# A change to a kernel

A Trainium2 kernel in raw Bass. Each change is traced through the code before it is run; then its result is given, and at the end why.

## The inputs

From the reference program:

~~~python
kernel_name = 'mk_xattn_ffn_d1_seqx_r2_16bc8c'
~~~

The reference program's inputs, by name, type and shape:

~~~text
x: float32 [4, 1024, 1024]
ctx_2048: float32 [4, 1024, 1024]
L0_ffn_pweight: float32 [1024, 1024, 4]
L0_ffn_nweight: float32 [1024, 1024, 4]
L0_ffn_exps: float32 [4]
L0_ffn_bexps: float32 [4]
L0_ffn_mask_weight: float32 [4]
L0_ffn_scale: float32 [1]
L0_ffn_pbias: float32 [1024, 4]
L0_ffn_nbias: float32 [1024, 4]
L0_ffn_biasscale: float32 [1]
~~~

## The kernel

This version passes the check below.

~~~python
import math
from contextlib import ExitStack
import concourse.bass as bass
from concourse import mybir
ALU = mybir.AluOpType
ACT = mybir.ActivationFunctionType
AX_X = mybir.AxisListType.X
F32 = mybir.dt.float32
F16 = mybir.dt.float16
BF16 = mybir.dt.bfloat16
P = 128
B, SEQ, DM = 4, 1024, 1024
NT = SEQ // P
TILES = B * NT
H, D = 16, 64
KT_N = DM // P
NBITS = 4
EPS = 1e-5
SCALE = D ** -0.5
P_SCALE = 1024.0
MASKED = -1e30
ROUND = 1.5 * 2 ** 23
GROUP = 4
GROUPS = H // GROUP
HPJ = [4, 4, 2, 2, 1, 1, 1, 1]
HEAD_STRIDE = [128, 256, 512, 512, 1024, 1024, 1024, 1024]
V_PLACES, K_PLACES = 10, 9
WCH = 256
NWCH = DM // WCH
CHUNKS = 32
PAIRS = 4
class Job:
    def __init__(self, n, t, q, chunk0):
        self.n, self.t, self.q = n, t, q
        self.i = t % NT
        self.heads = HPJ[self.i]
        self.head0 = q * self.heads
        self.keys = (self.i + 1) * P
        self.par = n % 2
        blocks = self.heads * (self.i + 1)
        count = -(-blocks // 4)
        size = -(-blocks // count)
        self.chunks = [(chunk0 + c, range(size * c, min(size * c + size, blocks))) for c in range(count)]
        self.group = GROUPS * t + self.head0 // GROUP
        self.opens_group = self.head0 % GROUP == 0
        self.closes_group = (self.head0 + self.heads) % GROUP == 0
JOBS, FIRST = [], []
for _t in range(TILES):
    FIRST.append(len(JOBS))
    for _q in range(H // HPJ[_t % NT]):
        JOBS.append(Job(len(JOBS), _t, _q, JOBS[-1].chunks[-1][0] + 1 if JOBS else 0))
FIRST.append(len(JOBS))
LAST_OF_GROUP = [j.n for j in JOBS if j.closes_group]
def steps(t):
    return FIRST[t + 1] - FIRST[t]
def batch_end(t):
    return FIRST[(t // NT + 1) * NT]
def linear_plan(t):
    n = steps(t) if t < TILES else 0
    if t < 5:
        return []
    if t < 8:
        return [(t - 5, 0, n)]
    if t == 8:
        return [(3, 0, n // 2), (4, n // 2, n // 2)]
    return [(t - 4, 0, n)]
def y_plan(t):
    if t < 4:
        return []
    if t < 7:
        return [(t - 4, False)]
    if t == 7:
        return [(3, False), (4, True)]
    return [(t - 3, False)]
TAIL = TILES - 4
MATMULS = 2 * 3 * KT_N
def matmuls_at(t, s):
    out = []
    for k, s0, n in linear_plan(t):
        if s0 <= s < s0 + n:
            out.append((k, MATMULS * (s - s0) // n, MATMULS * (s - s0 + 1) // n))
    return out
def c_step(t):
    return max(1, steps(t) // 8)
def stats_step(t):
    return max(1, steps(t) // 5)
def q_step(t):
    return {4: 2, 8: 3, 16: 6}[steps(t)]
def y_stats_step(t, late):
    return {4: 2, 8: 4, 16: 12 if late else 8}[steps(t)]
def y_step(t, late):
    return {4: 3, 8: 6, 16: 14 if late else 11}[steps(t)]
def weight_step(t, s):
    if t > 4 or (t == 4 and s >= CHUNKS + 2 - 24):
        return None
    return (0, 4, 8, 16, 24)[t] + s
def reached(eng, s, value):
    if value > 0:
        eng.wait_ge(s, value)
def build(nc, x, ctx_in, pweight, nweight, exps, bexps, mask_weight, scale, pbias, nbias, biasscale, out):
    x_t = x.rearrange("b (i p) d -> (b i) p d", p=P)
    c_t = ctx_in.rearrange("b (i p) d -> (b i) p d", p=P)
    out_t = out.rearrange("b (i p) d -> (b i) p d", p=P)
    pw_t = pweight.rearrange("(o p) (c k) n -> o c p (k n)", p=P, k=WCH)
    nw_t = nweight.rearrange("(o p) (c k) n -> o c p (k n)", p=P, k=WCH)
    with ExitStack() as stack:
        def sb(name, shape, dt):
            return stack.enter_context(nc.sbuf_tensor(name, shape, dt))
        def sem(name):
            return stack.enter_context(nc.semaphore(name))
        wt = sb("wt", [P, 2, KT_N, DM], F16)
        v16 = sb("v16", [P, V_PLACES, H, 2 * D], F16)
        kt16 = sb("kt16", [P, K_PLACES, H, P], F16)
        ring = sb("ring", [P, NT, DM], F32)
        cin = sb("cin", [P, DM], F32)
        norm32 = sb("norm32", [P, DM], F32)
        q16 = sb("q16", [P, H, 2 * D], F16)
        qt = sb("qt", [P, 2, H, P], F16)
        qs = sb("qs", [P, 2, H, P], F16)
        p32 = sb("p32", [P, 2, 8 * P], F32)
        pt_hi = sb("pt_hi", [P, 2, 8 * P], F16)
        pt_lo = sb("pt_lo", [P, 2, 8 * P], F16)
        osb = sb("osb", [P, 2, GROUP, 2 * D], F32)
        att = sb("att", [P, GROUP, D], F32)
        y16 = sb("y16", [P, 2, KT_N, P], F16)
        yt = sb("yt", [P, 2, 2 * KT_N, P], F16)
        bias_row = sb("bias_row", [P, DM], F32)
        id32 = sb("id32", [P, P], F32)
        idb = sb("idb", [P, P], BF16)
        maskb = sb("maskb", [P, P], BF16)
        half_neg = sb("half_neg", [P, 1], F32)
        mx = sb("mx", [P, 2, GROUP], F32)
        rowsum = sb("rowsum", [P, 2, H], F32)
        rinv = sb("rinv", [P, 2, GROUP], F32)
        stats = sb("stats", [P, 2, 12], F32)
        mv = sb("mv", [P, 2, 2], F32)
        rstd = sb("rstd", [P, 2, 3], F32)
        small = sb("small", [P, 18], F32)
        bvec = sb("bvec", [P, 8], F32)
        def as_f32(m, place):
            return m[:, place].rearrange("p h c -> p (h c)").bitcast(F32)
        pairs = [(as_f32(v16, 8), as_f32(v16, 9)), (as_f32(v16, 7), as_f32(kt16, 8)),
                 (as_f32(kt16, 7), as_f32(kt16, 6)), (as_f32(yt, 0), as_f32(yt, 1))]
        w32 = ring[:, 7, :]
        ones32 = y16[:, 0, 0:2, :].bitcast(F32).rearrange("p a b -> p (a b)")
        bits = y16[:, 1, 0, :].bitcast(F32).rearrange("p (a n) -> p a n", a=2)
        bdiag = norm32[:, :].rearrange("p (j q) -> p j q", j=8)
        coef = small[:, 14:18]
        slot = stack.enter_context(nc.psum_tensor("slot", [P, 2, 1024], F32))
        ptb = stack.enter_context(nc.psum_tensor("ptb", [P, 2, 512], F32))
        oacc = stack.enter_context(nc.psum_tensor("oacc", [P, GROUP, 2 * D], F32))
        ffnb = stack.enter_context(nc.psum_tensor("ffnb", [P, 512], F32))
        x_in = [sem(f"x_in{r}") for r in range(4)]
        c_in = sem("c_in")
        q_in = [sem(f"q_in{r}") for r in range(2)]
        qs_in = [sem(f"qs_in{r}") for r in range(2)]
        k_in = [sem(f"k_in{r}") for r in range(2)]
        y_in = [sem(f"y_in{r}") for r in range(2)]
        w_in = [sem(f"w_in{r}") for r in range(PAIRS)]
        wt_in = sem("wt_in")
        out_done = [sem(f"out_done{r}") for r in range(4)]
        small_in = sem("small_in")
        s_done, mx_ready, p_done = sem("s_done"), sem("mx_ready"), sem("p_done")
        t_done, hi_done, lo_done, pv_done = sem("t_done"), sem("hi_done"), sem("lo_done"), sem("pv_done")
        osb_done, osb_added = sem("osb_done"), sem("osb_added")
        rinv_ready, att_ready, x1_ready = sem("rinv_ready"), sem("att_ready"), sem("x1_ready")
        q_stats, q_mv, q_rs, q_norm, q_hi, q_lo = (sem("q_" + n) for n in ("stats", "mv", "rs", "norm", "hi", "lo"))
        y_stats, y_mv, y_rs, y_norm, y_hi, y_lo = (sem("y_" + n) for n in ("stats", "mv", "rs", "norm", "hi", "lo"))
        c_hi, c_lo = sem("c_hi"), sem("c_lo")
        bias_added, ffn_done, res_done = sem("bias_added"), sem("ffn_done"), sem("res_done")
        th_ready, d_ready, w_mul, w_sum, w_hi, w_lo = (
            sem("w_" + n) for n in ("tanh", "diff", "mul", "sum", "hi", "lo"))
        pool_const, coef_tanh, coef_step, bias_step = (
            sem(n) for n in ("pool_const", "coef_tanh", "coef_step", "bias_step"))
        bias_summed, bias_out = sem("bias_summed"), sem("bias_out")
        block = stack.enter_context(nc.Block())
        @block.sync
        def _(sp):
            def load_x(t):
                if t >= NT:
                    sp.wait_ge(out_done[(t - NT) % 4], 16 * ((t - NT) // 4 + 1))
                elif t == 7:
                    sp.wait_ge(w_lo, KT_N)
                sp.dma_start(ring[:, t % NT, :], x_t[t]).then_inc(x_in[t % 4], 16)
            def load_c(t):
                reached(sp, c_lo, t)
                sp.dma_start(cin[:, :], c_t[t]).then_inc(c_in, 16)
            def load_w(w):
                reached(sp, w_sum, w - PAIRS + 1)
                sp.dma_start(pairs[w % PAIRS][0], pw_t[w // NWCH, w % NWCH]).then_inc(w_in[w % PAIRS], 16)
                sp.dma_start(pairs[w % PAIRS][1], nw_t[w // NWCH, w % NWCH]).then_inc(w_in[w % PAIRS], 16)
            def turn_k(t):
                sp.wait_ge(c_lo, t + 1)
                if t >= K_PLACES:
                    sp.wait_ge(s_done, batch_end(t - K_PLACES))
                elif t >= 6:
                    sp.wait_ge(w_sum, CHUNKS)
                sp.dma_start_transpose(kt16[:, t % K_PLACES], v16[:, t % V_PLACES]).then_inc(k_in[t % 2], 16)
            def turn_q(t):
                sp.wait_ge(q_lo, t + 1)
                if t >= 2:
                    sp.wait_ge(s_done, FIRST[t - 1])
                sp.dma_start_transpose(qt[:, t % 2], q16[:, :, :]).then_inc(q_in[t % 2], 16)
            def swap_q(t):
                sp.wait_ge(q_in[t % 2], 16 * (t // 2 + 1))
                sp.dma_start(qs[0:D, t % 2], qt[D:P, t % 2]).then_inc(qs_in[t % 2], 16)
                sp.dma_start(qs[D:P, t % 2], qt[0:D, t % 2]).then_inc(qs_in[t % 2], 16)
            def turn_y(k):
                sp.wait_ge(y_lo, k + 1)
                if k < 2:
                    sp.wait_ge(w_sum, CHUNKS)
                else:
                    sp.wait_ge(ffn_done, 2 * (k - 2) + 2)
                sp.dma_start_transpose(yt[:, k % 2], y16[:, :, :, :].rearrange("p a k c -> p (a k) c")
                                       ).then_inc(y_in[k % 2], 16)
            def turn_w(o):
                sp.wait_ge(w_lo, o + 1)
                dst = wt[:, :, :, o * P:(o + 1) * P].rearrange("p a k c -> p (a k) c")
                sp.dma_start_transpose(dst, y16[:, :, :, :].rearrange("p a k c -> p (a k) c")).then_inc(wt_in, 16)
            def store(k):
                sp.wait_ge(res_done, 2 * k + 2)
                sp.dma_start(out_t[k], ring[:, k % NT, :]).then_inc(out_done[k % 4], 16)
            for at, src in ((0, exps), (4, bexps), (8, mask_weight), (12, scale), (13, biasscale)):
                n = src.shape[0]
                sp.dma_start(small[:, at:at + n], src.rearrange("(a n) -> a n", a=1).to_broadcast([P, n])
                             ).then_inc(small_in, 16)
            for k, src in enumerate((pbias, nbias)):
                sp.dma_start(bits[:, k, :], src.rearrange("(p j) n -> p (j n)", p=P)).then_inc(small_in, 16)
            load_x(0)
            load_c(0)
            load_x(1)
            load_w(0)
            load_x(2)
            load_w(1)
            turn_k(0)
            load_c(1)
            turn_q(0)
            swap_q(0)
            load_w(2)
            turn_k(1)
            load_c(2)
            turn_q(1)
            load_w(3)
            for t in range(TILES):
                n = steps(t)
                for s in range(n):
                    if s == 0:
                        if t >= 6:
                            for k, _, _ in linear_plan(t - 1)[-1:]:
                                store(k)
                        if t + 1 < TILES:
                            swap_q(t + 1)
                        ahead = {5: 7, 6: 8, 7: 9, 8: 10}.get(t, t + 3)
                        if t != 4 and ahead < TILES:
                            load_x(ahead)
                    if t == 8 and s == 3:
                        store(3)
                        load_x(11)
                    w = weight_step(t, s)
                    if w is not None:
                        if w >= 1 and w + 3 < CHUNKS:
                            load_w(w + 3)
                        if w >= 5 and w % NWCH == 1:
                            turn_w((w - 5) // NWCH)
                    if s == c_step(t) and t + 3 < TILES:
                        load_c(t + 3)
                    for k, late in y_plan(t):
                        if s == y_step(t, late):
                            turn_y(k)
                    if s == n - 1 and t + 2 < TILES:
                        turn_k(t + 2)
                        turn_q(t + 2)
            for k in range(TAIL - 1, TILES):
                store(k)
                if k + 2 >= TILES - 3 and k + 2 < TILES:
                    turn_y(k + 2)
            for r in range(4):
                sp.wait_ge(out_done[r], 16 * TILES // 4)
        @block.tensor
        def _(pe):
            def scores(j):
                i, t = j.i, j.t
                if j.n == 0:
                    pe.wait_ge(bias_out, 2)
                reached(pe, p_done, j.n - 1)
                if j.q == 0:
                    pe.wait_ge(qs_in[t % 2], 32 * (t // 2 + 1))
                    pe.wait_ge(k_in[t % 2], 16 * (t // 2 + 1))
                place0 = t - i
                for hh in range(j.heads):
                    h, base = j.head0 + hh, hh * HEAD_STRIDE[i]
                    first = 0
                    while first <= i:
                        place = (place0 + first) % K_PLACES
                        end = min(i + 1, first // 4 * 4 + 4, first + K_PLACES - place)
                        dst = slot[:, j.par, base + first * P:base + end * P]
                        keys = kt16[:, place:place + end - first, h, :]
                        pe.matmul(dst, qt[:, t % 2, h, :], keys, start=True, stop=False, skip_group_check=True)
                        last = pe.matmul(dst, qs[:, t % 2, h, :], keys, start=False, stop=end <= i,
                                         skip_group_check=True)
                        first = end
                    last = pe.matmul(slot[:, j.par, base + i * P:base + (i + 1) * P], idb[:, :], maskb[:, :],
                                     start=False, stop=True, skip_group_check=True)
                last.then_inc(s_done, 1)
            def transpose_p(j):
                pe.wait_ge(p_done, j.n + 1)
                for c, blocks in j.chunks:
                    reached(pe, lo_done, c - 1)
                    for at, k in enumerate(blocks):
                        last = pe.transpose(ptb[:, c % 2, at * P:(at + 1) * P], p32[:, j.par, k * P:(k + 1) * P],
                                            id32[:, :])
                    last.then_inc(t_done, 1)
            def values(j):
                if j.opens_group:
                    reached(pe, osb_done, j.group)
                pe.wait_ge(lo_done, j.chunks[-1][0] + 1)
                for hh in range(j.heads):
                    h = j.head0 + hh
                    for blk in range(j.i + 1):
                        k = hh * (j.i + 1) + blk
                        cols = slice(k * P, (k + 1) * P)
                        v = v16[:, (j.t - j.i + blk) % V_PLACES, h]
                        pe.matmul(oacc[:, h % GROUP, :], pt_hi[:, j.par, cols], v,
                                  start=blk == 0, stop=False, skip_group_check=True)
                        last = pe.matmul(oacc[:, h % GROUP, 0:D], pt_lo[:, j.par, cols], v[:, 0:D],
                                         start=False, stop=blk == j.i, skip_group_check=True)
                last.then_inc(pv_done, 1)
            def linear(k, m0, m1, spare=None):
                for m in range(m0, m1):
                    half, r = divmod(m, 3 * KT_N)
                    term, kk = divmod(r, KT_N)
                    a, c = ((0, 0), (1, 0), (0, 1))[term]
                    if m == 0:
                        pe.wait_ge(y_in[k % 2], 16 * (k // 2 + 1))
                        if k == 0:
                            pe.wait_ge(wt_in, 16 * KT_N)
                    dst = ffnb[:, :] if spare is None or half == 0 else spare
                    if r == 0 and (spare is None or k > TAIL or half == 0):
                        reached(pe, res_done, 2 * k + half - (k > TAIL))
                    last = pe.matmul(dst, yt[:, k % 2, a * KT_N + kk, :], wt[:, c, kk, half * 512:half * 512 + 512],
                                     start=r == 0, stop=r == 3 * KT_N - 1)
                    if r == 3 * KT_N - 1:
                        last.then_inc(ffn_done, 1)
            pe.wait_ge(pool_const, 9)
            pe.wait_ge(bias_step, 18)
            for j in range(8):
                last = pe.matmul(slot[:, 0, j * P:(j + 1) * P], ones32[:, :], bdiag[:, j, :], start=True, stop=True)
            last.then_inc(bias_summed, 1)
            scores(JOBS[0])
            scores(JOBS[1])
            for j in JOBS:
                if j.n + 2 < len(JOBS):
                    scores(JOBS[j.n + 2])
                if j.n > 0:
                    values(JOBS[j.n - 1])
                transpose_p(j)
                for k, m0, m1 in matmuls_at(j.t, j.q):
                    linear(k, m0, m1)
            values(JOBS[-1])
            pe.wait_ge(p_done, len(JOBS))
            for k in range(TAIL, TILES):
                linear(k, 0, MATMULS, slot[:, 0, 0:512])
        @block.scalar
        def _(act):
            def exponentials(j):
                act.wait_ge(mx_ready, j.n + 1)
                for hh in range(j.heads):
                    base = hh * HEAD_STRIDE[j.i]
                    last = nc.scalar.activation(
                        p32[:, j.par, hh * j.keys:(hh + 1) * j.keys], slot[:, j.par, base:base + j.keys],
                        ACT.Exp, bias=mx[:, j.par, hh:hh + 1], scale=1.0,
                        accum_out=rowsum[:, j.t % 2, j.head0 + hh:j.head0 + hh + 1])
                last.then_inc(p_done, 1)
            def high_parts(j):
                reached(act, pv_done, j.n - 1)
                for c, blocks in j.chunks:
                    act.wait_ge(t_done, c + 1)
                    nc.scalar.activation(pt_hi[:, j.par, P * blocks.start:P * blocks.stop],
                                         ptb[:, c % 2, 0:P * len(blocks)], ACT.Copy, scale=P_SCALE
                                         ).then_inc(hi_done, 1)
            def output(g):
                act.wait_ge(pv_done, LAST_OF_GROUP[g] + 1)
                reached(act, osb_added, g - 1)
                nc.scalar.activation(osb[:, g % 2], oacc[:, :, :], ACT.Copy, scale=1.0 / P_SCALE
                                     ).then_inc(osb_done, 1)
            def q_split(t):
                act.wait_ge(q_norm, t + 1)
                if t > 0:
                    act.wait_ge(q_in[(t - 1) % 2], 16 * ((t - 1) // 2 + 1))
                nc.scalar.copy(q16[:, :, 0:D], norm32[:, :].rearrange("p (h d) -> p h d", d=D)).then_inc(q_hi, 1)
            def c_split(t):
                act.wait_ge(c_in, 16 * (t + 1))
                if t >= V_PLACES:
                    act.wait_ge(pv_done, batch_end(t - V_PLACES))
                elif t >= 7:
                    act.wait_ge(w_sum, CHUNKS)
                nc.scalar.copy(v16[:, t % V_PLACES, :, 0:D], cin[:, :].rearrange("p (h d) -> p h d", d=D)
                               ).then_inc(c_hi, 1)
            def y_split(k):
                act.wait_ge(y_norm, k + 1)
                if k == 0:
                    act.wait_ge(wt_in, 16 * KT_N)
                else:
                    act.wait_ge(y_in[(k - 1) % 2], 16 * ((k - 1) // 2 + 1))
                nc.scalar.copy(y16[:, 0, :, :], norm32[:, :].rearrange("p (k c) -> p k c", c=P)).then_inc(y_hi, 1)
            def weights_high(o):
                act.wait_ge(w_sum, NWCH * (o + 1))
                reached(act, wt_in, 16 * o)
                nc.scalar.copy(y16[:, 0, :, :], w32.rearrange("p (k c) -> p k c", c=P)).then_inc(w_hi, 1)
            def chunk_tanh(w):
                act.wait_ge(w_in[w % PAIRS], 32 * (w // PAIRS + 1))
                for half in pairs[w % PAIRS]:
                    last = nc.scalar.activation(half, half, ACT.Tanh, scale=0.5)
                last.then_inc(th_ready, 1)
            def weights(w):
                if w >= 5 and w % NWCH == 1:
                    weights_high((w - 5) // NWCH)
                if w < CHUNKS:
                    chunk_tanh(w)
            act.wait_ge(small_in, 16 * 7)
            nc.scalar.activation(coef, small[:, 8:12], ACT.Tanh, scale=0.5).then_inc(coef_tanh, 1)
            act.wait_ge(bias_summed, 1)
            nc.scalar.copy(bias_row[:, :].rearrange("p (q j) -> p j q", j=8)[:, 0:4, :],
                           slot[:, 0, 0:512].rearrange("p (j q) -> p j q", j=4)).then_inc(bias_out, 1)
            c_split(0)
            q_split(0)
            c_split(1)
            q_split(1)
            exponentials(JOBS[0])
            exponentials(JOBS[1])
            for j in JOBS:
                t, s = j.t, j.q
                if j.opens_group and j.group > 0:
                    output(j.group - 1)
                high_parts(j)
                if j.n + 2 < len(JOBS):
                    exponentials(JOBS[j.n + 2])
                w = weight_step(t, s)
                if w is not None:
                    weights(w)
                if s == c_step(t) and t + 2 < TILES:
                    c_split(t + 2)
                if s == q_step(t) and t + 2 < TILES:
                    q_split(t + 2)
                for k, late in y_plan(t):
                    if s == y_step(t, late):
                        y_split(k)
            output(GROUPS * TILES - 1)
            for k in range(TILES - 3, TILES):
                y_split(k)
        @block.vector
        def _(dve):
            def maxima(j):
                dve.wait_ge(s_done, j.n + 1)
                src = slot[:, j.par, :].rearrange("p (h c) -> p h c", c=HEAD_STRIDE[j.i])
                nc.vector.tensor_reduce(mx[:, j.par, 0:j.heads], src[:, 0:j.heads, 0:j.keys], AX_X, ALU.max,
                                        negate=True).then_inc(mx_ready, 1)
            def low_parts(j):
                for c, blocks in j.chunks:
                    dve.wait_ge(hi_done, c + 1)
                    cols = slice(P * blocks.start, P * blocks.stop)
                    nc.vector.scalar_tensor_tensor(pt_lo[:, j.par, cols], ptb[:, c % 2, 0:P * len(blocks)], P_SCALE,
                                                   pt_hi[:, j.par, cols], ALU.mult, ALU.subtract
                                                   ).then_inc(lo_done, 1)
            def reciprocals(g):
                dve.wait_ge(pv_done, LAST_OF_GROUP[g] + 1)
                reached(dve, att_ready, g - 1)
                h0 = GROUP * (g % GROUPS)
                nc.vector.reciprocal(rinv[:, g % 2, :], rowsum[:, g // GROUPS % 2, h0:h0 + GROUP]
                                     ).then_inc(rinv_ready, 1)
            def moments(k, t, src, s_stats, s_mv, s_rs):
                reached(dve, s_rs, 3 * t)
                for half in range(2):
                    nc.vector.bn_stats(stats[:, k, 6 * half:6 * half + 6], src[:, 512 * half:512 * half + 512]
                                       ).then_inc(s_stats, 1)
                dve.wait_ge(s_stats, 2 * t + 2)
                nc.vector.bn_aggr(mv[:, k, :], stats[:, k, :]).then_inc(s_mv, 1)
            def q_moments(t):
                dve.wait_ge(x_in[t % 4], 16 * (t // 4 + 1))
                moments(0, t, ring[:, t % NT, :], q_stats, q_mv, q_rs)
            def y_moments(k):
                dve.wait_ge(x1_ready, GROUPS * (k + 1))
                moments(1, k, ring[:, k % NT, :], y_stats, y_mv, y_rs)
            def q_split(t):
                dve.wait_ge(q_hi, t + 1)
                nc.vector.tensor_tensor(q16[:, :, D:2 * D], norm32[:, :].rearrange("p (h d) -> p h d", d=D),
                                        q16[:, :, 0:D], ALU.subtract).then_inc(q_lo, 1)
            def c_split(t):
                dve.wait_ge(c_hi, t + 1)
                v = v16[:, t % V_PLACES]
                nc.vector.tensor_tensor(v[:, :, D:2 * D], cin[:, :].rearrange("p (h d) -> p h d", d=D),
                                        v[:, :, 0:D], ALU.subtract).then_inc(c_lo, 1)
            def y_split(k):
                dve.wait_ge(y_hi, k + 1)
                nc.vector.tensor_tensor(y16[:, 1, :, :], norm32[:, :].rearrange("p (k c) -> p k c", c=P),
                                        y16[:, 0, :, :], ALU.subtract).then_inc(y_lo, 1)
            def result(k, half, spare=None):
                if half == 0:
                    dve.wait_ge(bias_added, k + 1)
                dve.wait_ge(ffn_done, 2 * k + half + 1)
                cols = ring[:, k % NT, 512 * half:512 * half + 512]
                src = ffnb[:, :] if spare is None or half == 0 else spare
                nc.vector.tensor_tensor(cols, src, cols, ALU.add).then_inc(res_done, 1)
            def weights_sum(w):
                a = pairs[w % PAIRS][0].rearrange("p (k n) -> p k n", n=NBITS)
                dve.wait_ge(d_ready, w + 1)
                nc.vector.tensor_tensor(a, a, coef.unsqueeze(1).to_broadcast([P, WCH, NBITS]), ALU.mult
                                        ).then_inc(w_mul, 1)
                reached(dve, w_lo, w // NWCH)
                dve.wait_ge(w_mul, w + 1)
                nc.vector.tensor_reduce(w32[:, w % NWCH * WCH:(w % NWCH + 1) * WCH], a, AX_X, ALU.add
                                        ).then_inc(w_sum, 1)
            def weights_low(o):
                dve.wait_ge(w_hi, o + 1)
                nc.vector.tensor_tensor(y16[:, 1, :, :], w32.rearrange("p (k c) -> p k c", c=P), y16[:, 0, :, :],
                                        ALU.subtract).then_inc(w_lo, 1)
            def weights(w):
                if w >= 5 and w % NWCH == 1:
                    weights_low((w - 5) // NWCH)
                if 1 <= w <= CHUNKS:
                    weights_sum(w - 1)
            links = [0]
            def bias_link(ins):
                links[0] += 1
                ins.then_inc(bias_step, 1)
                dve.wait_ge(bias_step, links[0])
            dve.wait_ge(coef_tanh, 1)
            bias_link(nc.vector.tensor_scalar(coef, coef, 0.5, 0.5, ALU.mult, ALU.add))
            bias_link(nc.vector.tensor_tensor(coef, coef, small[:, 0:4], ALU.mult))
            bias_link(nc.vector.tensor_scalar(coef, coef, small[:, 12:13], 0.5, ALU.mult, ALU.mult))
            bias_link(nc.vector.tensor_tensor(bits[:, 0, :], bits[:, 0, :], bits[:, 1, :], ALU.subtract))
            bit = bits[:, 0, :].rearrange("p (j n) -> p j n", n=NBITS)
            bias_link(nc.vector.tensor_scalar(bvec[:, :], bit[:, :, 0], small[:, 4:5], None, ALU.mult))
            for n in range(1, NBITS):
                bias_link(nc.vector.scalar_tensor_tensor(bvec[:, :], bit[:, :, n], small[:, 4 + n:5 + n], bvec[:, :],
                                                         ALU.mult, ALU.add))
            levels = float(2 ** NBITS - 1)
            bias_link(nc.vector.tensor_scalar(bvec[:, :], bvec[:, :], 1.0, -1.0, ALU.min, ALU.max))
            bias_link(nc.vector.tensor_scalar(bvec[:, :], bvec[:, :], levels, ROUND, ALU.mult, ALU.add))
            bias_link(nc.vector.tensor_scalar(bvec[:, :], bvec[:, :], ROUND, 1.0 / levels, ALU.subtract, ALU.mult))
            bias_link(nc.vector.tensor_scalar(bvec[:, :], bvec[:, :], small[:, 13:14], None, ALU.mult))
            assert links[0] == 12
            dve.wait_ge(pool_const, 9)
            for j in range(8):
                ins = nc.vector.tensor_scalar(bdiag[:, j, :], id32[:, :], bvec[:, j:j + 1], None, ALU.mult)
                if j >= 2:
                    ins.then_inc(bias_step, 1)
            dve.wait_ge(bias_summed, 1)
            nc.vector.tensor_copy(bias_row[:, :].rearrange("p (q j) -> p j q", j=8)[:, 4:8, :],
                                  slot[:, 0, 512:1024].rearrange("p (j q) -> p j q", j=4)).then_inc(bias_out, 1)
            q_moments(0)
            c_split(0)
            q_split(0)
            q_moments(1)
            c_split(1)
            q_split(1)
            maxima(JOBS[0])
            maxima(JOBS[1])
            for j in JOBS:
                t, s = j.t, j.q
                if j.n + 2 < len(JOBS):
                    maxima(JOBS[j.n + 2])
                if j.opens_group and j.group > 0:
                    reciprocals(j.group - 1)
                low_parts(j)
                w = weight_step(t, s)
                if w is not None:
                    weights(w)
                if s == c_step(t) and t + 2 < TILES:
                    c_split(t + 2)
                if s == stats_step(t) and t + 2 < TILES:
                    q_moments(t + 2)
                if s == q_step(t) and t + 2 < TILES:
                    q_split(t + 2)
                for k, late in y_plan(t):
                    if s == y_stats_step(t, late):
                        y_moments(k)
                    if s == y_step(t, late):
                        y_split(k)
                for k, m0, m1 in matmuls_at(t, s):
                    for half in range(2):
                        if m0 < MATMULS // 2 * (half + 1) <= m1:
                            result(k, half)
            reciprocals(GROUPS * TILES - 1)
            spare = slot[:, 0, 0:512]
            for k in range(TAIL, TILES):
                if k + 1 < TILES:
                    y_moments(k + 1)
                    y_split(k + 1)
                result(k, 0, spare)
                result(k, 1, spare)
        @block.gpsimd
        def _(pool):
            def deviation(k, t, s_mv, s_rs, factor):
                pool.wait_ge(s_mv, t + 1)
                nc.gpsimd.tensor_scalar(rstd[:, k, 0:1], mv[:, k, 1:2], EPS, factor, ALU.add, ALU.mult
                                        ).then_inc(s_rs, 1)
                pool.wait_ge(s_rs, 3 * t + 1)
                nc.gpsimd.tensor_tensor(rstd[:, k, 1:2], rstd[:, k, 0:1], half_neg[:, :], ALU.pow).then_inc(s_rs, 1)
                pool.wait_ge(s_rs, 3 * t + 2)
                nc.gpsimd.tensor_scalar(rstd[:, k, 2:3], mv[:, k, 0:1], rstd[:, k, 1:2], -1.0, ALU.mult, ALU.mult
                                        ).then_inc(s_rs, 1)
                pool.wait_ge(s_rs, 3 * t + 3)
            def normalise(k, src, done):
                nc.gpsimd.tensor_scalar(norm32[:, :], src, rstd[:, k, 1:2], rstd[:, k, 2:3], ALU.mult, ALU.add
                                        ).then_inc(done, 1)
            def q_prepare(t, y_before):
                deviation(0, t, q_mv, q_rs, 1.0 / SCALE ** 2)
                reached(pool, q_lo, t)
                reached(pool, y_lo, y_before)
                normalise(0, ring[:, t % NT, :], q_norm)
            def y_prepare(k, q_before):
                deviation(1, k, y_mv, y_rs, 1.0)
                reached(pool, y_lo, k)
                pool.wait_ge(q_lo, q_before)
                normalise(1, ring[:, k % NT, :], y_norm)
                pool.wait_ge(y_norm, k + 1)
                row = ring[:, k % NT, :]
                nc.gpsimd.tensor_tensor(row, row, bias_row[:, :], ALU.add).then_inc(bias_added, 1)
            def add_attention(g):
                pool.wait_ge(osb_done, g + 1)
                reached(pool, x1_ready, g)
                o = osb[:, g % 2]
                nc.gpsimd.tensor_tensor(att[:, :, :], o[:, :, 0:D], o[:, :, D:2 * D], ALU.add).then_inc(osb_added, 1)
                pool.wait_ge(osb_added, g + 1)
                pool.wait_ge(rinv_ready, g + 1)
                nc.gpsimd.tensor_tensor(att[:, :, :], att[:, :, :],
                                        rinv[:, g % 2, :].unsqueeze(2).to_broadcast([P, GROUP, D]),
                                        ALU.mult).then_inc(att_ready, 1)
                pool.wait_ge(att_ready, g + 1)
                c0 = GROUP * D * (g % GROUPS)
                dst = ring[:, g // GROUPS % NT, c0:c0 + GROUP * D]
                nc.gpsimd.tensor_tensor(dst, dst, att[:, :, :].rearrange("p h d -> p (h d)"), ALU.add
                                        ).then_inc(x1_ready, 1)
            def difference(w):
                pool.wait_ge(th_ready, w + 1)
                a, c = pairs[w % PAIRS]
                nc.gpsimd.tensor_tensor(a, a, c, ALU.subtract).then_inc(d_ready, 1)
            nc.gpsimd.memset(id32[:, :], 0.0).then_inc(pool_const, 1)
            nc.gpsimd.memset(idb[:, :], 0.0).then_inc(pool_const, 1)
            nc.gpsimd.memset(maskb[:, :], 0.0).then_inc(pool_const, 1)
            nc.gpsimd.memset(ones32[:, :], 1.0).then_inc(pool_const, 1)
            nc.gpsimd.memset(half_neg[:, :], -0.5).then_inc(pool_const, 1)
            pool.wait_ge(pool_const, 5)
            for m in (id32, idb):
                nc.gpsimd.affine_select(out=m[:, :], in_=m[:, :], compare_op=ALU.not_equal, fill=1.0, base=0,
                                        pattern=[[-1, P]], channel_multiplier=1).then_inc(pool_const, 1)
            nc.gpsimd.affine_select(out=maskb[:, :], in_=maskb[:, :], compare_op=ALU.is_ge, fill=MASKED, base=0,
                                    pattern=[[-1, P]], channel_multiplier=1).then_inc(pool_const, 1)
            nc.gpsimd.memset(rowsum[:, :, :], 1.0).then_inc(pool_const, 1)
            pool.wait_ge(bias_summed, 1)
            q_prepare(0, 0)
            q_prepare(1, 0)
            made = 0
            for j in JOBS:
                t, s = j.t, j.q
                w = weight_step(t, s)
                if w is not None and w < CHUNKS:
                    difference(w)
                if j.opens_group and j.group > 0:
                    add_attention(j.group - 1)
                if s == stats_step(t) and t + 2 < TILES:
                    q_prepare(t + 2, made)
                for k, late in y_plan(t):
                    if s == y_stats_step(t, late):
                        y_prepare(k, min(t + 3, TILES))
                        made += 1
            add_attention(GROUPS * TILES - 1)
            for k in range(TILES - 3, TILES):
                y_prepare(k, TILES)
_INS = ['x', 'ctx_2048', 'L0_ffn_pweight', 'L0_ffn_nweight', 'L0_ffn_exps', 'L0_ffn_bexps', 'L0_ffn_mask_weight',
        'L0_ffn_scale', 'L0_ffn_pbias', 'L0_ffn_nbias', 'L0_ffn_biasscale']
def kernel(**inputs):
    import numpy as _np
    import concourse.bacc as _bacc
    from concourse.bass_utils import run_bass_kernel_spmd as _run
    nc = _bacc.Bacc("TRN2", target_bir_lowering=False, num_devices=1)
    arrays, args = {}, []
    for name in _INS:
        a = _np.ascontiguousarray(inputs[name])
        arrays[f"in_{name}_dram"] = a
        args.append(nc.dram_tensor(f"in_{name}_dram", a.shape, mybir.dt.from_np(a.dtype), kind="ExternalInput").ap())
    args.append(nc.dram_tensor("out_0_dram", (B, SEQ, DM), F32, kind="ExternalOutput").ap())
    build(nc, *args)
    r = _run(nc, [arrays], core_ids=[0])
    return r.results[0]["out_0_dram"]
~~~

## The check

Each version is built for the chip and then run in the instruction-level simulator with its race detector on. The run must end, and the outputs must be finite and agree with the reference within bounds. A version can fail by a data race, a semaphore race, a deadlock, NaN or inf, wrong values, a read of memory that it has not written, or a refusal by the build. The simulator fills memory that was never written with NaN and refuses most reads of bytes that still belong to an earlier tile.

## Change 1, to the kernel above

~~~diff
--- before.py
+++ after.py
@@ -65,13 +65,13 @@
         return [(3, 0, n // 2), (4, n // 2, n // 2)]
     return [(t - 4, 0, n)]
 def y_plan(t):
-    if t < 4:
+    if t < 4 or t >= TILES:
         return []
     if t < 7:
-        return [(t - 4, False)]
+        return [t - 4]
     if t == 7:
-        return [(3, False), (4, True)]
-    return [(t - 3, False)]
+        return [3, 4]
+    return [t - 3] + ([t - 2] if t == TILES - 1 else [])
 TAIL = TILES - 4
 MATMULS = 2 * 3 * KT_N
 def matmuls_at(t, s):
@@ -80,16 +80,24 @@
         if s0 <= s < s0 + n:
             out.append((k, MATMULS * (s - s0) // n, MATMULS * (s - s0 + 1) // n))
     return out
-def c_step(t):
-    return max(1, steps(t) // 8)
-def stats_step(t):
-    return max(1, steps(t) // 5)
-def q_step(t):
-    return {4: 2, 8: 3, 16: 6}[steps(t)]
-def y_stats_step(t, late):
-    return {4: 2, 8: 4, 16: 12 if late else 8}[steps(t)]
-def y_step(t, late):
-    return {4: 3, 8: 6, 16: 14 if late else 11}[steps(t)]
+Y_HI, Y_LO = {4: 0, 8: 0, 16: 0}, {4: 1, 8: 2, 16: 2}
+C_HI, C_LO = {4: 1, 8: 2, 16: 4}, {4: 2, 8: 4, 16: 6}
+Q_STEPS = {4: (0, 1, 2, 3), 8: (1, 2, 4, 6), 16: (3, 5, 8, 11)}
+BIAS = {4: 2, 8: 4, 16: 9}
+Y_LATE = {0: (10, 12, 14), 4: (12, 13, 14), TILES - 3: (12, 13, 14)}
+def q_at(t, s, part):
+    if t + 2 >= TILES:
+        return False
+    late = {5: (6, 7, 9, 11), 6: (6, 7, 9, 11), 7: (6, 7, 9, 11), 8: (1, 2, 3, 3)}
+    return s == late.get(t, Q_STEPS[steps(t)])[part]
+def y_begun(t, s):
+    late = [k for k in late_in(t) if Y_LATE[k][0] == s]
+    return late + ([k for k in y_plan(t + 1) if k not in Y_LATE] if s == steps(t) - 1 else [])
+def late_in(t):
+    return [k for k in y_plan(t) if k in Y_LATE]
+def y_at(t, s, part):
+    return [k for k in y_plan(t)
+            if s == (Y_LATE[k][part] if k in Y_LATE else (Y_HI, Y_LO)[part - 1][steps(t)])]
 def weight_step(t, s):
     if t > 4 or (t == 4 and s >= CHUNKS + 2 - 24):
         return None
@@ -250,6 +258,9 @@
                                 store(k)
                         if t + 1 < TILES:
                             swap_q(t + 1)
+                        if t == 8:
+                            turn_y(4)
+                    if s == (0 if 4 < t < 9 else n // 2):
                         ahead = {5: 7, 6: 8, 7: 9, 8: 10}.get(t, t + 3)
                         if t != 4 and ahead < TILES:
                             load_x(ahead)
@@ -262,17 +273,18 @@
                             load_w(w + 3)
                         if w >= 5 and w % NWCH == 1:
                             turn_w((w - 5) // NWCH)
-                    if s == c_step(t) and t + 3 < TILES:
+                    if s == C_LO[n] and t + 3 < TILES:
                         load_c(t + 3)
-                    for k, late in y_plan(t):
-                        if s == y_step(t, late):
+                    for k in y_at(t, s, 2):
+                        if k not in (4, TILES - 3):
                             turn_y(k)
                     if s == n - 1 and t + 2 < TILES:
                         turn_k(t + 2)
                         turn_q(t + 2)
+            turn_y(TILES - 3)
             for k in range(TAIL - 1, TILES):
                 store(k)
-                if k + 2 >= TILES - 3 and k + 2 < TILES:
+                if TILES - 3 < k + 2 < TILES:
                     turn_y(k + 2)
             for r in range(4):
                 sp.wait_ge(out_done[r], 16 * TILES // 4)
@@ -351,11 +363,12 @@
             for j in JOBS:
                 if j.n + 2 < len(JOBS):
                     scores(JOBS[j.n + 2])
-                if j.n > 0:
-                    values(JOBS[j.n - 1])
+                if j.n > 1:
+                    values(JOBS[j.n - 2])
                 transpose_p(j)
                 for k, m0, m1 in matmuls_at(j.t, j.q):
                     linear(k, m0, m1)
+            values(JOBS[-2])
             values(JOBS[-1])
             pe.wait_ge(p_done, len(JOBS))
             for k in range(TAIL, TILES):
@@ -430,23 +443,22 @@
             exponentials(JOBS[1])
             for j in JOBS:
                 t, s = j.t, j.q
-                if j.opens_group and j.group > 0:
-                    output(j.group - 1)
+                if j.n > 1 and JOBS[j.n - 2].closes_group:
+                    output(JOBS[j.n - 2].group)
                 high_parts(j)
                 if j.n + 2 < len(JOBS):
                     exponentials(JOBS[j.n + 2])
                 w = weight_step(t, s)
                 if w is not None:
                     weights(w)
-                if s == c_step(t) and t + 2 < TILES:
+                for k in y_at(t, s, 1):
+                    y_split(k)
+                if s == C_HI[steps(t)] and t + 2 < TILES:
                     c_split(t + 2)
-                if s == q_step(t) and t + 2 < TILES:
+                if q_at(t, s, 2):
                     q_split(t + 2)
-                for k, late in y_plan(t):
-                    if s == y_step(t, late):
-                        y_split(k)
             output(GROUPS * TILES - 1)
-            for k in range(TILES - 3, TILES):
+            for k in range(TILES - 2, TILES):
                 y_split(k)
         @block.vector
         def _(dve):
@@ -463,7 +475,7 @@
                                                    pt_hi[:, j.par, cols], ALU.mult, ALU.subtract
                                                    ).then_inc(lo_done, 1)
             def reciprocals(g):
-                dve.wait_ge(pv_done, LAST_OF_GROUP[g] + 1)
+                dve.wait_ge(p_done, LAST_OF_GROUP[g] + 1)
                 reached(dve, att_ready, g - 1)
                 h0 = GROUP * (g % GROUPS)
                 nc.vector.reciprocal(rinv[:, g % 2, :], rowsum[:, g // GROUPS % 2, h0:h0 + GROUP]
@@ -560,23 +572,22 @@
                 t, s = j.t, j.q
                 if j.n + 2 < len(JOBS):
                     maxima(JOBS[j.n + 2])
-                if j.opens_group and j.group > 0:
-                    reciprocals(j.group - 1)
+                if j.n > 1 and JOBS[j.n - 2].closes_group:
+                    reciprocals(JOBS[j.n - 2].group)
                 low_parts(j)
                 w = weight_step(t, s)
                 if w is not None:
                     weights(w)
-                if s == c_step(t) and t + 2 < TILES:
+                for k in y_at(t, s, 2):
+                    y_split(k)
+                if s == C_LO[steps(t)] and t + 2 < TILES:
                     c_split(t + 2)
-                if s == stats_step(t) and t + 2 < TILES:
+                if q_at(t, s, 0):
                     q_moments(t + 2)
-                if s == q_step(t) and t + 2 < TILES:
+                if q_at(t, s, 3):
                     q_split(t + 2)
-                for k, late in y_plan(t):
-                    if s == y_stats_step(t, late):
-                        y_moments(k)
-                    if s == y_step(t, late):
-                        y_split(k)
+                for k in y_begun(t, s):
+                    y_moments(k)
                 for k, m0, m1 in matmuls_at(t, s):
                     for half in range(2):
                         if m0 < MATMULS // 2 * (half + 1) <= m1:
@@ -584,9 +595,9 @@
             reciprocals(GROUPS * TILES - 1)
             spare = slot[:, 0, 0:512]
             for k in range(TAIL, TILES):
-                if k + 1 < TILES:
-                    y_moments(k + 1)
-                    y_split(k + 1)
+                if TILES - 3 < k + 2 < TILES:
+                    y_moments(k + 2)
+                    y_split(k + 2)
                 result(k, 0, spare)
                 result(k, 1, spare)
         @block.gpsimd
@@ -614,6 +625,7 @@
                 reached(pool, y_lo, k)
                 pool.wait_ge(q_lo, q_before)
                 normalise(1, ring[:, k % NT, :], y_norm)
+            def add_bias(k):
                 pool.wait_ge(y_norm, k + 1)
                 row = ring[:, k % NT, :]
                 nc.gpsimd.tensor_tensor(row, row, bias_row[:, :], ALU.add).then_inc(bias_added, 1)
@@ -651,23 +663,30 @@
             pool.wait_ge(bias_summed, 1)
             q_prepare(0, 0)
             q_prepare(1, 0)
-            made = 0
+            made, q_made = 0, 2
             for j in JOBS:
                 t, s = j.t, j.q
                 w = weight_step(t, s)
                 if w is not None and w < CHUNKS:
                     difference(w)
-                if j.opens_group and j.group > 0:
-                    add_attention(j.group - 1)
-                if s == stats_step(t) and t + 2 < TILES:
+                if j.n > 1 and JOBS[j.n - 2].closes_group:
+                    add_attention(JOBS[j.n - 2].group)
+                if q_at(t, s, 1):
                     q_prepare(t + 2, made)
-                for k, late in y_plan(t):
-                    if s == y_stats_step(t, late):
-                        y_prepare(k, min(t + 3, TILES))
-                        made += 1
+                    q_made += 1
+                for k in y_plan(t):
+                    if k not in Y_LATE and s == BIAS[steps(t)]:
+                        add_bias(k)
+                for k in y_begun(t, s):
+                    y_prepare(k, q_made)
+                    made += 1
+                for k in late_in(t):
+                    if s == Y_LATE[k][2]:
+                        add_bias(k)
             add_attention(GROUPS * TILES - 1)
-            for k in range(TILES - 3, TILES):
+            for k in range(TILES - 2, TILES):
                 y_prepare(k, TILES)
+                add_bias(k)
 _INS = ['x', 'ctx_2048', 'L0_ffn_pweight', 'L0_ffn_nweight', 'L0_ffn_exps', 'L0_ffn_bexps', 'L0_ffn_mask_weight',
         'L0_ffn_scale', 'L0_ffn_pbias', 'L0_ffn_nbias', 'L0_ffn_biasscale']
 def kernel(**inputs):
~~~

### Trace

1. Hunks in order.
- Schedule helpers: `y_plan` returns bare tile numbers and ends at TILES. New tables Y_HI/Y_LO, C_HI/C_LO, Q_STEPS, BIAS, Y_LATE and functions `q_at`, `y_begun`, `late_in`, `y_at`.
- SP: `turn_y(4)` moves to t=8, s=0. `load_x` moves to s=n//2 outside tiles 5..8. `load_c` is at C_LO. `turn_y(29)` comes after the loop, and the tail turns 30 and 31.
- PE: `values` lags by two jobs, touching oacc, pt_hi, pt_lo, v16 and pv_done.
- ACT: `output` lags by two jobs; the y, c and q splits move; the tail splits 30 and 31.
- DVE: `reciprocals` waits on p_done instead of pv_done and lags by two; moments and splits move; the tail handles `k + 2`.
- Pool: `add_bias` is separated from `y_prepare`, `q_made` is counted, attention lags by two.

2. Are pt_hi/pt_lo overwritten while `values(j-2)` still reads them? `high_parts(j)` has `reached(act, pv_done, j.n - 1)`, which is exactly completion of job n-2. PE issues `values(JOBS[j.n - 2])` before `transpose_p(j)`, so the wait can be met. `low_parts(j)` waits hi_done, which follows that pv_done wait. Job 2 needs pv_done 1 and values(0) is issued in iteration 2. The last iteration issues values(-3), then `values(JOBS[-2])` and `values(JOBS[-1])` follow. Every job is covered once.

3. oacc: can the next group open early? `values` of an opening job waits `osb_done >= group`. If job m closes g-1, ACT runs output(g-1) in iteration m+2 before high_parts, and PE reaches values(m+1) in iteration m+3. Order holds and no cycle forms. Tile 31 uses one head per job, so JOBS[-2] closes nothing and the final `output(127)` is the only one left over.

4. v16 reuse with later values: tile 10 is split at t=8, s=1, and ACT waits `pv_done >= batch_end(0)` = FIRST[8]. values(FIRST[8]-1) is issued in iteration FIRST[8]+1, that very one, and high_parts there already waited for the same count. Tile 18 at t=16, s=1 is the same case. DVE's low half waits c_hi. Closed.

5. `reciprocals`: rowsum is written by `exponentials`, whose last instruction increments p_done. The ScalarE queue is strict FIFO per the Trainium skill's PSUM page, and completion of the last head's activation comes after those before it on that in-order pipeline. So p_done = LAST+1 covers the sums. Is rowsum[t%2] overwritten by tile t+2 first? The shortest tile has 4 jobs: reciprocals for tile t's last group is DVE iteration FIRST[t+1]+1, while maxima(FIRST[t+2]) is at FIRST[t+1]+2. The exponentials wait on that later DVE instruction's mx_ready. rinv[g%2] is protected by `att_ready >= g-1`. Did the dropped pv_done wait guard anything else on DVE? pt_lo and v16 go through hi_done and c_hi, as in steps 2 and 4.

6. q chain, n=4: moments s=0, prepare s=1, ACT s=2, DVE s=3. At t=0, load_x(2) is in the prologue. At t=8 the steps are 1,2,3,3: load_x(10) is issued at t=8, s=0 after store(2). At t=9, q_moments(11) at s=0 uses load_x(11) from t=8, s=3. load_x(12) at t=9, s=2 waits out_done[0] >= 32, given by store(4) at t=9, s=0. In general load_x(t+3) waits for store(t-5), issued at s=0 of the same tile.

7. norm32 is shared by q and y. q_prepare(10, made=6) at t=8, s=2 waits y_lo 6, made by DVE at s=1. For n=8, Y_LO=2 and prepare s=2; for n=16, 2 against 5. The other way, y_prepare(0) at t=4, s=10 has q_made=7 and waits q_lo 7, while DVE splits q(6) at s=11. Is that a cycle? ACT's q_hi is at s=8, and DVE at s=10 and 11 needs only earlier Pool work; ACT's y_split(0) is s=12. No cycle. y_prepare(4) at t=7, s=12 needs q_lo 10, made at s=11. y_prepare(5) at s=15 needs y_lo 5, made at s=14.

8. y16 and yt around tile 8. y_split(5) on ACT at t=8, s=0 waits y_in[0] >= 48, from turn_y(4). SP issues it after store(2) and swap_q(9); it needs y_lo 5 (t=7, s=14) and ffn_done 6 (linear(2) in tile 7). Then turn_y(5) at s=1 waits y_lo 6 and ffn_done 8, the latter from linear(3) at s=0,1. linear(3) needs only turn_y(3) and results whose add_bias(3) ran at t=7, s=9. PE's scores for tile 9 at s=2 need swap_q(9), already ahead in SP. No block. linear(4) at s=2,3 uses yt[0], ready. For k=0, y_split waits wt_in 128, whose last turn_w is at w=33, t=4, s=9.

9. `add_bias` separation: does deviation(k+1) overwrite rstd or the row out of turn? Sequence: prepare 0 s=10, add 0 s=14, prepare 1 s=15 in tile 4; prepare 3 end of tile 6, add 3 t=7 s=9, prepare 4 s=12, add 4 s=14, prepare 5 s=15. Each add waits `y_norm >= k+1`, so the norm read is finished before the row changes and before the next deviation. y_moments finished before, by y_mv. bias_added counts rise in order 1..32; k=5 adds at t=8, s=2 and linear(5) is tile 9.

10. x1 readiness: y_moments(k=t-2) at the end of tile t needs 4(k+1) groups. Tile t-2's last group is added at FIRST[t-1]+1, earlier. k=29 at t=31, s=12 is also ready. y_plan(32) is empty, so nothing is begun at the last step.

11. Tail. turn_y(29) waits y_lo 30 (t=31, s=14) and ffn_done 56 (linear(27), tile 31). ACT y_split(30) waits y_in[1] from it. DVE at k=28 runs moments 30 and split 30 before result(28). Does split 30 need result(28)? Its chain is turn_y(29), Pool y_prepare(30), y_lo 30: no. result(28) gives res_done 58, then store(28) and turn_y(30) with ffn_done 58. DVE at k=29 runs split 31, which needs turn_y(30): already enabled. linear(29) needs res_done 57 and 58. result(29) gives 60, store(29), turn_y(31), linear(31). PE's use of slot as spare follows `p_done >= len(JOBS)`. All counts are met.

12. cin: load_c(t+3) waits c_lo t+3, made at C_LO of tile t; ACT's C_HI is earlier (1<2, 2<4, 4<6). At t=0, c(2) was loaded in the prologue. No new operand shape or allocation appears.

13. Nothing found reaches a failure. The riskiest new access is the rowsum read after p_done rather than pv_done, closed by `dve.wait_ge(p_done, LAST_OF_GROUP[g] + 1)` and by maxima following it before reuse. Next is the tail order, closed in step 11. Forecast: the run ends with correct values.

Verdict before the run: it passes the check (chance of passing: 88 in 100).

### Result

The version passed the check. It also gave the right result on a Trainium2 chip.

## Why change 1 passed

A near version deadlocked:

~~~text
DeadlockException: Deadlock detected!
simulate(): machine quiescent with 35 timeline(s) still parked — deadlock:
  core 0 I-14414: parked on SemWait { wait: SyncWait { sync_type: semaphore, id: 124, ant_name: Some("mx_ready"), wait_mode: sem_ge_imm, wait_value: Some(47), wait_reg: None }, receive_overhead_ns: 8 }
  core 0 I-17833: parked on SemWait { wait: SyncWait { sync_type: semaphore, id: 103, ant_name: Some("x_in3"), wait_mode: sem_ge_imm, wait_value: Some(32), wait_reg: None }, receive_overhead_ns: 11 }
[cut]
~~~

From that version to this one (the hunks that bear on the fault; 3 others are left out):

~~~diff
--- before.py
+++ after.py
@@ -83,8 +83,12 @@
 Y_HI, Y_LO = {4: 0, 8: 0, 16: 0}, {4: 1, 8: 2, 16: 2}
 C_HI, C_LO = {4: 1, 8: 2, 16: 4}, {4: 2, 8: 4, 16: 6}
-Q_STATS, Q_NORM = {4: 0, 8: 1, 16: 3}, {4: 1, 8: 2, 16: 5}
-Q_HI, Q_LO = {4: 2, 8: 4, 16: 8}, {4: 3, 8: 6, 16: 11}
+Q_STEPS = {4: (0, 1, 2, 3), 8: (1, 2, 4, 6), 16: (3, 5, 8, 11)}
 BIAS = {4: 2, 8: 4, 16: 9}
 Y_LATE = {0: (10, 12, 14), 4: (12, 13, 14), TILES - 3: (12, 13, 14)}
+def q_at(t, s, part):
+    if t + 2 >= TILES:
+        return False
+    late = {5: (6, 7, 9, 11), 6: (6, 7, 9, 11), 7: (6, 7, 9, 11), 8: (1, 2, 3, 3)}
+    return s == late.get(t, Q_STEPS[steps(t)])[part]
 def y_begun(t, s):
     late = [k for k in late_in(t) if Y_LATE[k][0] == s]
@@ -257,5 +261,5 @@
                         if t == 8:
                             turn_y(4)
-                    if s == n // 2:
+                    if s == (0 if 4 < t < 9 else n // 2):
                         ahead = {5: 7, 6: 8, 7: 9, 8: 10}.get(t, t + 3)
                         if t != 4 and ahead < TILES:
@@ -579,7 +583,7 @@
                 if s == C_LO[steps(t)] and t + 2 < TILES:
                     c_split(t + 2)
-                if s == Q_STATS[steps(t)] and t + 2 < TILES:
+                if q_at(t, s, 0):
                     q_moments(t + 2)
-                if s == Q_LO[steps(t)] and t + 2 < TILES:
+                if q_at(t, s, 3):
                     q_split(t + 2)
                 for k in y_begun(t, s):
~~~

The easiest place to break is tile 5, where the load of x for tile 7 and its use share one tile. `ahead` maps 5 to 7, and DVE's `q_moments(7)` waits x_in[3] >= 32. In the version that passed, `if s == (0 if 4 < t < 9 else n // 2):` issues `load_x(7)` at s=0. Its own wait, w_lo 8, is met by work at tile 4, s=9. The `late` table puts the moments at s=6.

In the near version the load stood at s=8 and the moments at s=3. Between them SP issues `load_c(8)` at s=6, whose `reached(sp, c_lo, t)` needs c_lo 8. DVE makes that in `c_split(7)` at s=6, behind the parked moments. SP waits for DVE and DVE for SP.

The message fits. The x_in3 wait of 32 is that of `q_moments(7)`. FIRST[5] is 40, so DVE stops in iteration 43. The mx_ready wait of 47 is for job 46, whose maxima come in iteration 44. The list is cut, so the SP link is traced from the code. By the printed lines, either the earlier load or the later moments alone would break this cycle (not run).

The rule is the code's: each queue is in order, so a wait must not stand ahead of work that its own signal needs.

The trace in hindsight. The forecast was right. Step 6 came nearest: it paired loads with moments for tiles 8 and 9. It left out tiles 5 to 7, where load and moments also share a tile and where the near version hung. Step 12 recited `load_c(t+3) waits c_lo t+3` without setting it between load and moments. So the reasons cover the real risk only in part, and step 13 named the rowsum read as riskiest instead.

Step 5 extends strict FIFO to completion of earlier activations; the cited page says only that the queue is FIFO, so that is an inference. The passing simulator run and the right result on the chip showed no fault there. The passes also bear out the tail order of step 11.

To carry over. When loads and their uses are rescheduled by step tables, check each tile whose load and first use fall in the same tile. List every wait that the loading queue meets before the load, and ask whether the parked consumer's engine must still signal it.
